# L1 attention: the q/k transpose moves from TensorE to the DRAM block exchange, with projection one unit earlier and new buffer counts

A Trainium2 kernel in Tile, reviewed for correctness before it was run.

## The reference

~~~python
import numpy as np
import jax
import jax.numpy as jnp
def _softmax(x, axis=-1):
    return jax.nn.softmax(x, axis=axis)
def _gelu(x):
    return jax.nn.gelu(x, approximate=True)
def _silu(x):
    return jax.nn.silu(x)
def _sigmoid(x):
    return jax.nn.sigmoid(x)
def _layernorm(x, axis=-1, eps=1e-05):
    m = jnp.mean(x, axis=axis, keepdims=True)
    v = jnp.var(x, axis=axis, keepdims=True)
    return (x - m) / jnp.sqrt(v + eps)
def _scatter_add(tgt, idx, src, axis=0):
    return tgt.at[idx].add(src)
def _segment_sum(src, seg, n):
    return jax.ops.segment_sum(src, seg, n)
kernel_name = 'mk_adaln_ffn_d2_seqx_r8_d34ab4'
def setup_inputs(seed: int=0):
    np.random.seed(seed)
    _w = jnp.asarray
    def _rec_inputs():
        import jax
        import jax.numpy as jnp
        _rk = jax.random.key(seed)
        x = -0.000125 + 0.9999 * jax.random.normal(jax.random.fold_in(_rk, 1), (8, 128, 512), jnp.float32)
        _lenS = 128 - jax.random.randint(jax.random.fold_in(_rk, 7), (8,), 0, max(1, 128 // 4) + 1, jnp.int32)
        _lenS2 = 128 - jax.random.randint(jax.random.fold_in(_rk, 8), (8,), 0, max(1, 128 // 4) + 1, jnp.int32)
        itok_B_3_7 = jax.random.randint(jax.random.fold_in(_rk, 11), (8,), 3, 8, jnp.int32)
        itok_Bx16_0_63 = jax.random.randint(jax.random.fold_in(_rk, 12), (8, 16), 0, 64, jnp.int32)
        itok_B_207_1644 = jax.random.randint(jax.random.fold_in(_rk, 13), (8,), 207, 1645, jnp.int32)
        return (x, itok_B_3_7, itok_Bx16_0_63, itok_B_207_1644)
    x, itok_B_3_7, itok_Bx16_0_63, itok_B_207_1644 = _rec_inputs()
    def _L0_cond_setup():
        import jax, jax.numpy as jnp
        import numpy as np
        MAX_LORAS, OUT, IN = (8, 512, 512)
        B, S = (4, 256)
        key = jax.random.key(seed)
        k1, k2, k3 = jax.random.split(key, 3)
        x = jax.random.normal(k1, (B, S, IN), dtype=jnp.float32)
        weight = jax.random.normal(k2, (MAX_LORAS, OUT, IN), dtype=jnp.float32) * 0.02
        adapter_ids = jax.random.randint(k3, (B,), 0, MAX_LORAS, dtype=jnp.int32)
        return {'x': x, 'weight': weight, 'adapter_ids': adapter_ids}
    _L0_cond_all = _L0_cond_setup()
    _L0_cond_in = {k: v for k, v in _L0_cond_all.items() if k in ('weight',)}
    del _L0_cond_all
    def _L0_ffn_setup():
        import jax, jax.numpy as jnp
        import numpy as np
        B, S, D_IN, D_OUT = (2, 256, 512, 512)
        E, K, R = (8, 2, 16)
        SCALING = 32.0 / 16.0
        key = jax.random.key(seed)
        ks = jax.random.split(key, 6)
        x = jax.random.normal(ks[0], (B, S, D_IN), dtype=jnp.float32)
        gate_w = jax.random.normal(ks[1], (E, D_IN), dtype=jnp.float32) * 0.02
        base_w = jax.random.normal(ks[2], (D_OUT, D_IN), dtype=jnp.float32) * 0.02
        base_b = jax.random.normal(ks[3], (D_OUT,), dtype=jnp.float32) * 0.02
        lora_A = jax.random.normal(ks[4], (E, R, D_IN), dtype=jnp.float32) * 0.02
        lora_B = jax.random.normal(ks[5], (E, D_OUT, R), dtype=jnp.float32) * 0.02
        return {'x': x, 'gate_w': gate_w, 'base_w': base_w, 'base_b': base_b, 'lora_A': lora_A, 'lora_B': lora_B}
    _L0_ffn_all = _L0_ffn_setup()
    _L0_ffn_in = {k: v for k, v in _L0_ffn_all.items() if k in ('gate_w', 'base_w', 'base_b', 'lora_A', 'lora_B')}
    del _L0_ffn_all
    def _L1_cond_setup():
        import jax, jax.numpy as jnp
        import numpy as np
        B, S, HID = (4, 128, 512)
        D, HQ, HK = (128, 32, 8)
        PAGES, PSIZE, NPP = (64, 32, 16)
        THETA = 10000.0
        EPS = 1e-06
        SCALE = 1.0 / float(np.sqrt(D))
        def _rmsnorm(t, w):
            var = jnp.mean(t * t, axis=-1, keepdims=True)
            return t * jax.lax.rsqrt(var + EPS) * w
        def _rope(t, pos):
            inv_freq = 1.0 / THETA ** (jnp.arange(0, D, 2, dtype=jnp.float32) / D)
            freqs = pos[..., None].astype(jnp.float32) * inv_freq
            cos = jnp.cos(freqs)[:, :, None, :]
            sin = jnp.sin(freqs)[:, :, None, :]
            t1, t2 = (t[..., :D // 2], t[..., D // 2:])
            return jnp.concatenate([t1 * cos - t2 * sin, t2 * cos + t1 * sin], axis=-1)
        key = jax.random.key(seed)
        ks = jax.random.split(key, 10)
        x = jax.random.normal(ks[0], (B, S, HID), jnp.float32)
        Wq = jax.random.normal(ks[1], (HQ * D, HID), jnp.float32) * 0.02
        Wk = jax.random.normal(ks[2], (HK * D, HID), jnp.float32) * 0.02
        Wv = jax.random.normal(ks[3], (HK * D, HID), jnp.float32) * 0.02
        Wo = jax.random.normal(ks[4], (HID, HQ * D), jnp.float32) * 0.02
        q_norm_w = jax.random.uniform(ks[5], (D,), jnp.float32)
        k_norm_w = jax.random.uniform(ks[6], (D,), jnp.float32)
        k_cache = jax.random.normal(ks[7], (PAGES, PSIZE, HK, D), jnp.float32)
        v_cache = jax.random.normal(ks[8], (PAGES, PSIZE, HK, D), jnp.float32)
        block_table = jnp.arange(B * NPP, dtype=jnp.int32).reshape(B, NPP)
        cache_seqlens = jax.random.randint(ks[9], (B,), 0, 475).astype(jnp.int32)
        return dict(x=x, Wq=Wq, Wk=Wk, Wv=Wv, Wo=Wo, q_norm_w=q_norm_w, k_norm_w=k_norm_w, k_cache=k_cache, v_cache=v_cache, block_table=block_table, cache_seqlens=cache_seqlens)
    _L1_cond_all = _L1_cond_setup()
    _L1_cond_in = {k: v for k, v in _L1_cond_all.items() if k in ('Wq', 'Wk', 'Wv', 'Wo', 'q_norm_w', 'k_norm_w', 'k_cache', 'v_cache')}
    del _L1_cond_all
    def _L1_ffn_setup():
        import jax, jax.numpy as jnp
        import numpy as np
        IN_F = 512
        OUT_F = 512
        RANK = 8
        NUM_EXPERTS = 64
        TOP_K = 16
        ROUTER_DIM = 16
        ALPHA = 32
        SCALING = ALPHA / TOP_K
        BOTTLENECK = NUM_EXPERTS * RANK
        key = jax.random.key(seed)
        ks = jax.random.split(key, 5)
        x = jax.random.normal(ks[0], (4, 512, IN_F), dtype=jnp.float32)
        bound_a = float(np.sqrt(6.0 / IN_F))
        A_w = jax.random.uniform(ks[1], (BOTTLENECK, IN_F), jnp.float32, -bound_a, bound_a)
        B_w = jax.random.normal(ks[2], (OUT_F, BOTTLENECK), dtype=jnp.float32) * 0.02
        Wq_w = jax.random.normal(ks[3], (ROUTER_DIM, IN_F), dtype=jnp.float32) * 0.02
        keys = jax.random.normal(ks[4], (NUM_EXPERTS, ROUTER_DIM), dtype=jnp.float32) * 0.01
        return {'x': x, 'A_w': A_w, 'B_w': B_w, 'Wq_w': Wq_w, 'keys': keys}
    _L1_ffn_all = _L1_ffn_setup()
    _L1_ffn_in = {k: v for k, v in _L1_ffn_all.items() if k in ('A_w', 'B_w', 'Wq_w', 'keys')}
    del _L1_ffn_all
    return {'x': x, 'itok_B_3_7': itok_B_3_7, 'itok_Bx16_0_63': itok_Bx16_0_63, 'itok_B_207_1644': itok_B_207_1644, 'L0_cond_weight': _L0_cond_in['weight'], 'L0_ffn_gate_w': _L0_ffn_in['gate_w'], 'L0_ffn_base_w': _L0_ffn_in['base_w'], 'L0_ffn_base_b': _L0_ffn_in['base_b'], 'L0_ffn_lora_A': _L0_ffn_in['lora_A'], 'L0_ffn_lora_B': _L0_ffn_in['lora_B'], 'L1_cond_Wq': _L1_cond_in['Wq'], 'L1_cond_Wk': _L1_cond_in['Wk'], 'L1_cond_Wv': _L1_cond_in['Wv'], 'L1_cond_Wo': _L1_cond_in['Wo'], 'L1_cond_q_norm_w': _L1_cond_in['q_norm_w'], 'L1_cond_k_norm_w': _L1_cond_in['k_norm_w'], 'L1_cond_k_cache': _L1_cond_in['k_cache'], 'L1_cond_v_cache': _L1_cond_in['v_cache'], 'L1_ffn_A_w': _L1_ffn_in['A_w'], 'L1_ffn_B_w': _L1_ffn_in['B_w'], 'L1_ffn_Wq_w': _L1_ffn_in['Wq_w'], 'L1_ffn_keys': _L1_ffn_in['keys']}
def reference(x, itok_B_3_7, itok_Bx16_0_63, itok_B_207_1644, L0_cond_weight, L0_ffn_gate_w, L0_ffn_base_w, L0_ffn_base_b, L0_ffn_lora_A, L0_ffn_lora_B, L1_cond_Wq, L1_cond_Wk, L1_cond_Wv, L1_cond_Wo, L1_cond_q_norm_w, L1_cond_k_norm_w, L1_cond_k_cache, L1_cond_v_cache, L1_ffn_A_w, L1_ffn_B_w, L1_ffn_Wq_w, L1_ffn_keys):
    import jax
    import jax.numpy as jnp
    def _L0_cond_ref(x, weight, adapter_ids):
        import jax, jax.numpy as jnp
        import numpy as np
        MAX_LORAS, OUT, IN = (8, 512, 512)
        B, S = (4, 256)
        w = weight[adapter_ids]
        return jnp.einsum('bsi,boi->bso', x, w)
    def _L0_ffn_ref(x, gate_w, base_w, base_b, lora_A, lora_B):
        import jax, jax.numpy as jnp
        import numpy as np
        B, S, D_IN, D_OUT = (2, 256, 512, 512)
        E, K, R = (8, 2, 16)
        SCALING = 32.0 / 16.0
        gate_logits = jnp.einsum('bsd,ed->bse', x, gate_w)
        weights, selected = jax.lax.top_k(gate_logits, K)
        weights = jax.nn.softmax(weights.astype(jnp.float32), axis=2).astype(x.dtype)
        result = jnp.einsum('bsd,od->bso', x, base_w) + base_b
        w_full = jnp.sum(jax.nn.one_hot(selected, E, dtype=x.dtype) * weights[..., None], axis=2)
        low = jnp.einsum('bsd,erd->ebsr', x, lora_A)
        lora_out = jnp.einsum('ebsr,eor,bse->bso', low, lora_B, w_full)
        result = result + SCALING * lora_out
        return result
    def _L1_cond_ref(x, Wq, Wk, Wv, Wo, q_norm_w, k_norm_w, k_cache, v_cache, block_table, cache_seqlens):
        import jax, jax.numpy as jnp
        import numpy as np
        B, S, HID = (4, 128, 512)
        D, HQ, HK = (128, 32, 8)
        PAGES, PSIZE, NPP = (64, 32, 16)
        THETA = 10000.0
        EPS = 1e-06
        SCALE = 1.0 / float(np.sqrt(D))
        def _rmsnorm(t, w):
            var = jnp.mean(t * t, axis=-1, keepdims=True)
            return t * jax.lax.rsqrt(var + EPS) * w
        def _rope(t, pos):
            inv_freq = 1.0 / THETA ** (jnp.arange(0, D, 2, dtype=jnp.float32) / D)
            freqs = pos[..., None].astype(jnp.float32) * inv_freq
            cos = jnp.cos(freqs)[:, :, None, :]
            sin = jnp.sin(freqs)[:, :, None, :]
            t1, t2 = (t[..., :D // 2], t[..., D // 2:])
            return jnp.concatenate([t1 * cos - t2 * sin, t2 * cos + t1 * sin], axis=-1)
        bsz, seqlen, _ = x.shape
        q = jnp.einsum('bsd,ed->bse', x, Wq).reshape(bsz, seqlen, HQ, D)
        k = jnp.einsum('bsd,ed->bse', x, Wk).reshape(bsz, seqlen, HK, D)
        v = jnp.einsum('bsd,ed->bse', x, Wv).reshape(bsz, seqlen, HK, D)
        q = _rmsnorm(q, q_norm_w)
        k = _rmsnorm(k, k_norm_w)
        pos = cache_seqlens[:, None] + jnp.arange(seqlen)[None, :]
        q = _rope(q, pos)
        k = _rope(k, pos)
        L = NPP * PSIZE
        kc = k_cache[block_table].reshape(bsz, L, HK, D)
        vc = v_cache[block_table].reshape(bsz, L, HK, D)
        k_all = jnp.concatenate([kc, k], axis=1)
        v_all = jnp.concatenate([vc, v], axis=1)
        valid_c = jnp.arange(L)[None, :] < cache_seqlens[:, None]
        valid = jnp.concatenate([valid_c, jnp.ones((bsz, seqlen), dtype=bool)], axis=1)
        rep = HQ // HK
        k_all = jnp.repeat(k_all, rep, axis=2)
        v_all = jnp.repeat(v_all, rep, axis=2)
        scores = jnp.einsum('bqhd,bkhd->bhqk', q, k_all) * SCALE
        scores = jnp.where(valid[:, None, None, :], scores, -1e+30)
        probs = jax.nn.softmax(scores, axis=-1)
        o = jnp.einsum('bhqk,bkhd->bqhd', probs, v_all)
        o = o.reshape(bsz, seqlen, HQ * D)
        return jnp.einsum('bse,de->bsd', o, Wo)
    def _L1_ffn_ref(x, A_w, B_w, Wq_w, keys):
        import jax, jax.numpy as jnp
        import numpy as np
        IN_F = 512
        OUT_F = 512
        RANK = 8
        NUM_EXPERTS = 64
        TOP_K = 16
        ROUTER_DIM = 16
        ALPHA = 32
        SCALING = ALPHA / TOP_K
        BOTTLENECK = NUM_EXPERTS * RANK
        q = jnp.einsum('bsd,rd->bsr', x, Wq_w)
        scores = jnp.einsum('bsr,er->bse', q, keys)
        top_vals, top_idx = jax.lax.top_k(scores, TOP_K)
        top_w = jax.nn.softmax(top_vals, axis=-1)
        gate = jnp.sum(jax.nn.one_hot(top_idx, NUM_EXPERTS, dtype=top_w.dtype) * top_w[..., None], axis=-2)
        z = jnp.einsum('bsd,nd->bsn', x, A_w)
        z = z.reshape(*z.shape[:-1], NUM_EXPERTS, RANK)
        z_gated = (z * gate[..., None]).reshape(*z.shape[:-2], BOTTLENECK)
        out = jnp.einsum('bsn,on->bso', z_gated, B_w) * SCALING
        return out
    x = x + _L0_ffn_ref(_L0_cond_ref(x, L0_cond_weight, itok_B_3_7), L0_ffn_gate_w, L0_ffn_base_w, L0_ffn_base_b, L0_ffn_lora_A, L0_ffn_lora_B)
    x = x + _L1_ffn_ref(_L1_cond_ref(x, L1_cond_Wq, L1_cond_Wk, L1_cond_Wv, L1_cond_Wo, L1_cond_q_norm_w, L1_cond_k_norm_w, L1_cond_k_cache, L1_cond_v_cache, itok_Bx16_0_63, itok_B_207_1644), L1_ffn_A_w, L1_ffn_B_w, L1_ffn_Wq_w, L1_ffn_keys)
    return x
_drawn_inputs = setup_inputs
def setup_inputs(seed=0):
    import zlib
    import numpy as np
    out = dict(_drawn_inputs(seed))
    spreads = {}
    factors = {'L0_ffn_gate_w': 2.886,
     'L0_ffn_base_b': 3.072,
     'L1_cond_Wq': 8.0,
     'L1_cond_Wk': 8.0,
     'L1_cond_Wv': 8.0,
     'L1_cond_Wo': 8.0,
     'L1_cond_q_norm_w': 8.0,
     'L1_cond_k_norm_w': 8.0,
     'L1_cond_k_cache': 8.0,
     'L1_cond_v_cache': 8.0,
     'L1_ffn_A_w': 8.0,
     'L1_ffn_B_w': 8.0,
     'L1_ffn_Wq_w': 8.0,
     'L1_ffn_keys': 8.0}
    for name, (base, spread) in spreads.items():
        noise = np.random.default_rng([zlib.crc32(name.encode()), seed]).standard_normal(out[name].shape)
        drawn = base * np.exp(spread * noise) if base else spread * noise
        out[name] = jnp.asarray(drawn.astype(out[name].dtype))
    for name, factor in factors.items():
        out[name] = (out[name] * factor).astype(out[name].dtype)
    return out
~~~

## The kernel before

This version passed the check below.

~~~python
from contextlib import ExitStack
import concourse.bass as bass
import concourse.tile as tile
from concourse import mybir
from concourse.bass import ds
from concourse.masks import make_identity
from concourse._compat import with_exitstack
F32 = mybir.dt.float32
I32 = mybir.dt.int32
AF = mybir.ActivationFunctionType
ALU = mybir.AluOpType
AX = mybir.AxisListType
PSUM = bass.MemoryType.PSUM
P = 128
B = 8
S = 128
DM = 512
NC = DM // P
E0, K0, R0 = 8, 2, 16
SC0 = 2.0
D = 128
HKV, REP = 8, 4
NH = REP + 1
PAGES, PSIZE, NPP = 64, 32, 16
L = NPP * PSIZE
LC = L // P
NK = L + S
GH = HKV // 2
QD = P // 32
EPS = 1e-6
SCALE = D ** -0.5
E1, R1, RD = 64, 8, 16
SC1 = 2.0
BIG = 3.0e38
MASKED = 1.0e30
PI = 3.141592653589793
PI_LOW = 3.1415925
INV_2PI = 0.15915494309189535
ROUND = 12582912.0
C1 = 6.28125
C2 = 0.0019340515136718750
C3 = 2.0 * PI - C1 - C2
@with_exitstack
def adaln_ffn_kernel(
    ctx: ExitStack,
    tc: tile.TileContext,
    x: bass.AP,
    lora_ids: bass.AP,
    pages: bass.AP,
    lens: bass.AP,
    w0: bass.AP,
    base_w: bass.AP,
    base_b: bass.AP,
    gate_low: bass.AP,
    lora_b: bass.AP,
    wqkv: bass.AP,
    wo: bass.AP,
    norm_w: bass.AP,
    kc: bass.AP,
    vc: bass.AP,
    aw: bass.AP,
    bw: bass.AP,
    wr: bass.AP,
    keys: bass.AP,
    inv_freq: bass.AP,
    out: bass.AP,
):
    nc = tc.nc
    ctx.enter_context(tc.manual_schedule(engines={mybir.EngineType.SP}))
    const = ctx.enter_context(tc.tile_pool(name="const", bufs=1))
    keep = ctx.enter_context(tc.tile_pool(name="keep", bufs=1))
    wp = ctx.enter_context(tc.tile_pool(name="wp", bufs=GH))
    kvp = ctx.enter_context(tc.tile_pool(name="kvp", bufs=2))
    ids = const.tile([1, B], I32, name="ids")
    nc.sync.dma_start(out=ids, in_=lora_ids)
    pg = const.tile([1, B * NPP], I32, name="pg")
    nc.sync.dma_start(out=pg, in_=pages)
    ident = const.tile([P, P], F32, name="ident")
    make_identity(nc, ident)
    half_pi = const.tile([P, 1], F32, name="half_pi")
    nc.gpsimd.memset(half_pi, PI / 2)
    mhalf = const.tile([P, NH], F32, name="mhalf")
    nc.gpsimd.memset(mhalf, -0.5)
    nw = const.tile([P, 2, D], F32, name="nw")
    nc.gpsimd.dma_start(
        out=nw, in_=norm_w.rearrange("o (t d) -> o t d", t=2).to_broadcast([P, 2, D])
    )
    nc.vector.tensor_scalar_mul(nw[:, 0, :], nw[:, 0, :], -SCALE)
    kidx = const.tile([P, NK], F32, name="kidx")
    nc.gpsimd.memset(kidx[:, L:], -BIG)
    lenf = const.tile([P, B], F32, name="lenf")
    cos = const.tile([P, B, D // 2], F32, name="cos")
    sin = const.tile([P, B, D // 2], F32, name="sin")
    x1T = keep.tile([P, B, NC, S], F32, name="x1T")
    yp = ctx.enter_context(tc.tile_pool(name="yp", bufs=3))
    dram = ctx.enter_context(tc.tile_pool(name="dram", bufs=1, space=bass.MemoryType.DRAM))
    y_d = [dram.tile([P, DM], F32, name=f"yd_{b}") for b in range(B)]
    ya_t = {}
    def load_y(st):
        t = yp.tile([P, DM], F32, tag="ya", name=f"ya_{st}")
        nc.sync.dma_start(out=t, in_=y_d[st % B])
        ya_t[st] = t
    wq_t, wo_t = {}, {}
    def load_q(g, eng):
        t = wp.tile([P, NC, (REP + 2) * D], F32, tag="wqkv", name=f"wqkv_{g}")
        eng.dma_start(out=t, in_=wqkv[g].rearrange("(c p) n -> p c n", p=P))
        wq_t[g] = t
    def load_o(g, eng):
        t = wp.tile([P, REP, DM], F32, tag="wo", name=f"wo_{g}")
        eng.dma_start(out=t, in_=wo[g].rearrange("h p n -> p h n"))
        wo_t[g] = t
    kv_t = {}
    def gather(step, first=0, end=NPP):
        hf, b = divmod(step, B)
        if first == 0:
            kv_t[step] = (
                kvp.tile([P, NPP, GH, PSIZE], F32, tag="kt", name=f"kt_{step}"),
                kvp.tile([P, LC, GH * D], F32, tag="vt", name=f"vt_{step}"),
            )
        kt, vt = kv_t[step]
        per = P // PSIZE
        for j in range(first, end):
            at = b * NPP + j
            page = nc.sync.value_load(pg[0:1, at : at + 1], min_val=0, max_val=PAGES - 1)
            nc.sync.dma_start(
                out=kt[:, j, :, :].rearrange("p g t -> p (g t)"),
                in_=kc[hf, ds(page, 1)].rearrange("o p f -> p (o f)"),
            )
            r0 = (j % per) * PSIZE
            nc.sync.dma_start(
                out=vt[r0 : r0 + PSIZE, j // per, :],
                in_=vc[hf, ds(page, 1)].rearrange("o p f -> p (o f)"),
            )
    with ExitStack() as l0:
        w0p = l0.enter_context(tc.tile_pool(name="w0p", bufs=1))
        p2 = l0.enter_context(tc.tile_pool(name="l0_2", bufs=2))
        sm = l0.enter_context(tc.tile_pool(name="l0_s", bufs=3))
        ps = l0.enter_context(tc.tile_pool(name="l0_ps", bufs=2, space=PSUM))
        loaded = {}
        def l0_load(b):
            xb = p2.tile([P, DM], F32, tag="xb", name=f"xb_{b}")
            nc.sync.dma_start(out=xb, in_=x[b])
            wt = p2.tile([P, NC, DM], F32, tag="wt", name=f"wt_{b}")
            a = nc.sync.value_load(ids[0:1, b : b + 1], min_val=0, max_val=E0 - 1)
            nc.sync.dma_start(
                out=wt, in_=w0[ds(a, 1)].rearrange("o (c p) n -> p (o c) n", p=P)
            )
            loaded[b] = (xb, wt)
        l0_load(0)
        glw = w0p.tile([P, NC, E0 + E0 * R0], F32, name="glw")
        nc.scalar.dma_start(out=glw, in_=gate_low.rearrange("(c p) n -> p c n", p=P))
        bww = w0p.tile([P, NC, DM], F32, name="bww")
        nc.scalar.dma_start(out=bww, in_=base_w.rearrange("(c p) n -> p c n", p=P))
        lb = w0p.tile([P, DM], F32, name="lb")
        nc.scalar.dma_start(out=lb, in_=lora_b)
        bias = w0p.tile([P, DM], F32, name="bias")
        nc.scalar.dma_start(out=bias, in_=base_b.to_broadcast([P, DM]))
        l0_load(1)
        nc.gpsimd.iota(
            kidx[:, :L],
            pattern=[[1, L]],
            base=0,
            channel_multiplier=0,
            allow_small_or_imprecise_dtypes=True,
        )
        pf = w0p.tile([P, 1], F32, name="pf")
        nc.gpsimd.iota(
            pf,
            pattern=[[0, 1]],
            base=0,
            channel_multiplier=1,
            allow_small_or_imprecise_dtypes=True,
        )
        leni = w0p.tile([P, B], I32, name="leni")
        nc.gpsimd.dma_start(out=leni, in_=lens.to_broadcast([P, B]))
        nc.vector.tensor_copy(lenf, leni)
        pos = w0p.tile([P, B], F32, name="pos")
        nc.vector.tensor_scalar(pos, lenf, pf, None, ALU.add)
        fr = w0p.tile([P, D // 2], F32, name="fr")
        nc.gpsimd.dma_start(out=fr, in_=inv_freq.to_broadcast([P, D // 2]))
        ang = w0p.tile([P, B, D // 2], F32, name="ang")
        kk = w0p.tile([P, B, D // 2], F32, name="kk")
        nc.vector.tensor_tensor(
            ang,
            pos.unsqueeze(2).to_broadcast([P, B, D // 2]),
            fr.unsqueeze(1).to_broadcast([P, B, D // 2]),
            ALU.mult,
        )
        nc.vector.tensor_scalar(kk, ang, INV_2PI, ROUND, ALU.mult, ALU.add)
        nc.vector.tensor_scalar(kk, kk, ROUND, None, ALU.subtract)
        for part in (C1, C2, C3):
            nc.vector.scalar_tensor_tensor(ang, kk, -part, ang, ALU.mult, ALU.add)
        nc.vector.tensor_scalar(ang, ang, PI_LOW, -PI_LOW, ALU.min, ALU.max)
        nc.vector.scalar_tensor_tensor(kk, ang, -1.0, ang, ALU.mult, ALU.max)
        nc.scalar.activation(sin, ang, AF.Sin)
        nc.scalar.activation(cos, kk, AF.Sin, bias=half_pi, scale=-1.0)
        state = {}
        def l0_first(b):
            xb, wt = loaded.pop(b)
            tp = ps.tile([P, NC, S], F32, tag="tp", name=f"xtp_{b}")
            for c in range(NC):
                nc.tensor.transpose(tp[:, c, :], xb[:, c * P : (c + 1) * P], ident)
            xT = p2.tile([P, NC, S], F32, tag="xT", name=f"xT_{b}")
            nc.scalar.copy(xT, tp)
            xbb = p2.tile([P, DM], F32, tag="xbb", name=f"xbb_{b}")
            nc.gpsimd.tensor_tensor(xbb, xb, bias, ALU.add)
            cp = ps.tile([P, NC, S], F32, tag="cp", name=f"cp_{b}")
            for o in range(NC):
                for c in range(NC):
                    nc.tensor.matmul(
                        out=cp[:, o, :],
                        lhsT=wt[:, c, o * P : (o + 1) * P],
                        rhs=xT[:, c, :],
                        start=(c == 0),
                        stop=(c == NC - 1),
                    )
            cT = p2.tile([P, NC, S], F32, tag="cT", name=f"cT_{b}")
            nc.vector.tensor_copy(cT, cp)
            gl = ps.tile([P, E0 + E0 * R0], F32, tag="gl", name=f"gl_{b}")
            for c in range(NC):
                nc.tensor.matmul(
                    out=gl, lhsT=cT[:, c, :], rhs=glw[:, c, :], start=(c == 0), stop=(c == NC - 1)
                )
            bp = ps.tile([P, DM], F32, tag="bp", name=f"bp_{b}")
            for c in range(NC):
                nc.tensor.matmul(
                    out=bp, lhsT=cT[:, c, :], rhs=bww[:, c, :], start=(c == 0), stop=False
                )
            lg = sm.tile([P, E0 + 8], F32, tag="lg", name=f"lg_{b}")
            nc.gpsimd.memset(lg[:, E0:], BIG)
            nc.vector.tensor_copy(lg[:, :E0], gl[:, :E0])
            top = sm.tile([P, 8], F32, tag="top", name=f"top_{b}")
            nc.vector.max(out=top, in_=lg[:, :E0])
            nv = sm.tile([P, 1], F32, tag="nv", name=f"nv_{b}")
            nc.vector.tensor_scalar_mul(nv, top[:, 0:1], -1.0)
            nc.vector.memset(top[:, K0:], BIG)
            rep = sm.tile([P, E0 + 8], F32, tag="rep", name=f"rep_{b}")
            nc.vector.match_replace(out=rep, in_to_replace=top, in_values=lg, imm_value=-BIG)
            ex = sm.tile([P, E0], F32, tag="ex", name=f"ex_{b}")
            nc.scalar.activation(ex, lg[:, :E0], AF.Exp, bias=nv)
            wf = sm.tile([P, E0], F32, tag="wf", name=f"wf_{b}")
            nc.vector.tensor_tensor(wf, rep[:, :E0], lg[:, :E0], ALU.not_equal)
            nc.vector.tensor_tensor(wf, wf, ex, ALU.mult)
            den = sm.tile([P, 1], F32, tag="den", name=f"den_{b}")
            nc.vector.reduce_sum(den, wf, axis=AX.X)
            nc.vector.reciprocal(den, den)
            nc.vector.tensor_scalar(wf, wf, den, SC0, ALU.mult, ALU.mult)
            low = p2.tile([P, E0, R0], F32, tag="low", name=f"low_{b}")
            nc.vector.tensor_tensor(
                low,
                gl[:, E0:].rearrange("p (e r) -> p e r", e=E0),
                wf.unsqueeze(2).to_broadcast([P, E0, R0]),
                ALU.mult,
            )
            state[b] = (bp, low, xbb)
        def l0_second(b):
            bp, low, xbb = state.pop(b)
            tp = ps.tile([P, NC, S], F32, tag="tp", name=f"ltp_{b}")
            nc.tensor.transpose(tp[:, 0, :], low.rearrange("p e r -> p (e r)"), ident)
            lowT = p2.tile([P, S], F32, tag="lowT", name=f"lowT_{b}")
            nc.scalar.copy(lowT, tp[:, 0, :])
            nc.tensor.matmul(out=bp, lhsT=lowT, rhs=lb, start=False, stop=True)
            x1 = p2.tile([P, DM], F32, tag="x1", name=f"x1_{b}")
            nc.vector.tensor_tensor(x1, bp, xbb, ALU.add)
            state[b] = x1
        def l0_third(b):
            x1 = state.pop(b)
            tp = ps.tile([P, NC, S], F32, tag="tp", name=f"x1tp_{b}")
            for c in range(NC):
                nc.tensor.transpose(tp[:, c, :], x1[:, c * P : (c + 1) * P], ident)
            nc.scalar.copy(x1T[:, b], tp)
        for t in range(B + 2):
            if t < B:
                l0_first(t)
                if t + 2 < B:
                    l0_load(t + 2)
                elif t + 2 == B:
                    gather(0)
                if t == 0:
                    load_q(0, nc.gpsimd)
                    load_o(0, nc.gpsimd)
                elif t == 2:
                    load_q(1, nc.gpsimd)
                    load_o(1, nc.gpsimd)
            if 1 <= t < B + 1:
                l0_second(t - 1)
            if t >= 2:
                l0_third(t - 2)
        for g in range(2, GH):
            load_q(g, nc.gpsimd)
            load_o(g, nc.gpsimd)
    with ExitStack() as l1:
        l1.enter_context(
            tc.manual_schedule(
                engines={
                    mybir.EngineType.PE,
                    mybir.EngineType.DVE,
                    mybir.EngineType.Activation,
                    mybir.EngineType.Pool,
                }
            )
        )
        wk1 = l1.enter_context(tc.tile_pool(name="l1_1", bufs=1))
        wk2 = l1.enter_context(tc.tile_pool(name="l1_2", bufs=2))
        pp = l1.enter_context(tc.tile_pool(name="l1_p", bufs=4))
        sm = l1.enter_context(tc.tile_pool(name="l1_s", bufs=4))
        dram_x = l1.enter_context(
            tc.tile_pool(name="dram_x", bufs=2, space=bass.MemoryType.DRAM)
        )
        ps_s = l1.enter_context(tc.tile_pool(name="ps_s", bufs=2, space=PSUM))
        ps_1 = l1.enter_context(tc.tile_pool(name="ps_1", bufs=1, space=PSUM))
        units = [(st, st // B * GH + j) for st in range(2 * B) for j in range(GH)]
        NU = len(units)
        q_t, kv_ps, rs_t, qk_t, qkT_t, vn_t = {}, {}, {}, {}, {}, {}
        p_t, pb_t, pT_t, den_t, o_t, oT_t, y_t = {}, {}, {}, {}, {}, {}, {}
        mask_t, tab_t, px_t = {}, {}, {}
        def make_step(st):
            b = st % B
            m = wk2.tile([P, NK], F32, tag="mask", name=f"mask_{st}")
            nc.vector.tensor_scalar(m, kidx, lenf[:, b : b + 1], MASKED, ALU.is_ge, ALU.mult)
            mask_t[st] = m
            t = wk2.tile([P, 2, 4, D // 2], F32, tag="tab", name=f"tab_{st}")
            nwv = nw.rearrange("p i (t d) -> p (i t) d", t=2)
            for i, f in enumerate((cos, sin)):
                nc.gpsimd.tensor_tensor(
                    t[:, i], nwv, f[:, b, :].unsqueeze(1).to_broadcast([P, 4, D // 2]), ALU.mult
                )
            tab_t[st] = t
        def project_q(u):
            st, g = units[u]
            q = ps_1.tile([P, REP * D], F32, tag="q", name=f"q_{u}")
            for c in range(NC):
                nc.tensor.matmul(
                    out=q,
                    lhsT=x1T[:, st % B, c, :],
                    rhs=wq_t[g][:, c, : REP * D],
                    start=(c == 0),
                    stop=(c == NC - 1),
                )
            q_t[u] = q
        def project_kv(u):
            st, g = units[u]
            kv = ps_1.tile([P, 2 * D], F32, tag="kv", name=f"kv_{u}")
            for c in range(NC):
                nc.tensor.matmul(
                    out=kv,
                    lhsT=x1T[:, st % B, c, :],
                    rhs=wq_t[g][:, c, REP * D :],
                    start=(c == 0),
                    stop=(c == NC - 1),
                )
            kv_ps[u] = kv
        def norms(u):
            q, kv = q_t[u], kv_ps[u]
            ss = sm.tile([P, NH], F32, tag="ss", name=f"ss_{u}")
            sq = wk1.tile([P, D], F32, tag="sq", name=f"sq_{u}")
            for h in range(NH):
                src = q[:, h * D : (h + 1) * D] if h < REP else kv[:, :D]
                nc.scalar.activation(sq, src, AF.Square, accum_out=ss[:, h : h + 1])
            vn = wk2.tile([P, D], F32, tag="vn", name=f"vn_{u}", bufs=4)
            nc.scalar.copy(vn, kv[:, D:])
            vn_t[u] = vn
            nc.gpsimd.tensor_scalar(ss, ss, 1.0 / D, EPS, ALU.mult, ALU.add)
            rs = sm.tile([P, NH], F32, tag="rs", name=f"rs_{u}")
            nc.gpsimd.tensor_tensor(rs, ss, mhalf, ALU.pow)
            rs_t[u] = rs
        def rotate(u):
            st, g = units[u]
            q, kv, rs, tab = q_t.pop(u), kv_ps.pop(u), rs_t[u], tab_t[st]
            ca = wk1.tile([P, NH, 2, D // 2], F32, tag="ca", name=f"ca_{u}")
            sa = wk1.tile([P, NH, 2, D // 2], F32, tag="sa", name=f"sa_{u}")
            for i, o in enumerate((ca, sa)):
                ov = o.rearrange("p h t d -> p h (t d)")
                tv = tab[:, i].rearrange("p (i t) d -> p i (t d)", t=2)
                nc.vector.tensor_tensor(
                    ov[:, :REP, :],
                    q.rearrange("p (h d) -> p h d", h=REP),
                    tv[:, 0:1, :].to_broadcast([P, REP, D]),
                    ALU.mult,
                )
            for i, o in enumerate((ca, sa)):
                ov = o.rearrange("p h t d -> p h (t d)")
                tv = tab[:, i].rearrange("p (i t) d -> p i (t d)", t=2)
                nc.vector.scalar_tensor_tensor(
                    ov[:, REP, :], kv[:, :D], rs[:, REP:NH], tv[:, 1, :], ALU.mult, ALU.mult
                )
            nc.vector.tensor_tensor(ca[:, :, 0, :], ca[:, :, 0, :], sa[:, :, 1, :], ALU.subtract)
            nc.vector.tensor_tensor(ca[:, :, 1, :], ca[:, :, 1, :], sa[:, :, 0, :], ALU.add)
            qk_t[u] = ca
        def transpose_qk(u):
            qk = qk_t.pop(u)
            t = ps_s.tile([P, 2 * 512], F32, tag="s", name=f"tq_{u}")
            for h in range(NH):
                nc.tensor.transpose(
                    t[:, h * S : (h + 1) * S], qk[:, h].rearrange("p t d -> p (t d)"), ident
                )
            qkT = wk2.tile([P, NH, S], F32, tag="qkT", name=f"qkT_{u}")
            nc.scalar.copy(qkT.rearrange("p h s -> p (h s)"), t[:, : NH * S])
            qkT_t[u] = qkT
        s_t = {}
        def scores(u, h):
            st, g = units[u]
            kt, _ = kv_t[st]
            qkT = qkT_t[u]
            s = ps_s.tile([P, 2 * 512], F32, tag="s", name=f"s_{u}_{h}")
            nc.tensor.matmul(
                out=s[:, :L], lhsT=qkT[:, h, :], rhs=kt[:, :, g % GH, :], start=True, stop=True
            )
            nc.tensor.matmul(
                out=s[:, L:NK], lhsT=qkT[:, h, :], rhs=qkT[:, REP, :], start=True, stop=True
            )
            s_t[u, h] = s
        def mask_exp(u, h):
            st, g = units[u]
            p = pp.tile([P, NK], F32, tag="p", name=f"p_{u}_{h}")
            low = sm.tile([P, 1], F32, tag="low", name=f"low_{u}_{h}")
            nc.vector.tensor_tensor_reduce(
                out=p,
                in0=s_t.pop((u, h))[:, :NK],
                in1=mask_t[st],
                scale=rs_t[u][:, h : h + 1],
                scalar=BIG,
                op0=ALU.add,
                op1=ALU.min,
                accum_out=low,
            )
            den = sm.tile([P, 1], F32, tag="den", name=f"den_{u}_{h}")
            nc.scalar.activation(p, p, AF.Exp, bias=low, scale=-1.0, accum_out=den)
            p_t[u, h], den_t[u, h] = p, den
        def normalize(u, h):
            den = den_t.pop((u, h))
            nc.vector.reciprocal(den, den)
            nc.gpsimd.tensor_scalar(p_t[u, h], p_t[u, h], den, 1.0, ALU.mult, ALU.mult)
        def blocks(u, h):
            if h == 0:
                pb_t[u] = wk1.tile([P, QD, REP * (LC + 1) * 32], F32, tag="pb", name=f"pb_{u}")
            w = (LC + 1) * 32
            nc.vector.transpose(
                pb_t[u][:, :, h * w : (h + 1) * w].rearrange("p i (j a) -> p j i a", a=32),
                p_t.pop((u, h)).rearrange("p (j i a) -> p j i a", i=QD, a=32),
            )
        def exchange_out(u):
            pb = pb_t.pop(u)
            w = REP * (LC + 1) * 32
            m = dram_x.tile([QD, 32, QD, w], F32, tag="px", name=f"px_{u}")
            for i in range(QD):
                nc.sync.dma_start(
                    out=m[:, :, i, :].rearrange("k b f -> b k f"), in_=pb[i * 32 : (i + 1) * 32]
                )
            px_t[u] = m
        def exchange_in(u):
            pT = wk2.tile([P, QD, REP * (LC + 1) * 32], F32, tag="pT", name=f"pT_{u}")
            nc.sync.dma_start(out=pT, in_=px_t.pop(u).rearrange("k b i f -> (k b) i f"))
            pT_t[u] = pT
        def values(u):
            st, g = units[u]
            _, vt = kv_t[st]
            j = g % GH
            pT = pT_t.pop(u).rearrange("p i (h j a) -> p j i h a", h=REP, a=32)
            o = ps_1.tile([P, REP * S], F32, tag="o", name=f"o_{u}")
            for c in range(LC + 1):
                nc.tensor.matmul(
                    out=o,
                    lhsT=vt[:, c, j * D : (j + 1) * D] if c < LC else vn_t.pop(u),
                    rhs=pT[:, c],
                    start=(c == 0),
                    stop=(c == LC),
                )
            o_t[u] = o
        def evict_o(u):
            oT = wk1.tile([P, REP, S], F32, tag="oT", name=f"oT_{u}")
            nc.scalar.copy(
                oT.rearrange("p h (i a) -> p h i a", a=32),
                o_t.pop(u).rearrange("p (i h a) -> p h i a", i=QD, h=REP),
            )
            oT_t[u] = oT
        def output(u, h):
            st, g = units[u]
            if h == 0:
                y_t[u] = ps_1.tile([P, DM], F32, tag="y", name=f"y_{u}")
            nc.tensor.matmul(
                out=y_t[u],
                lhsT=oT_t[u][:, h, :],
                rhs=wo_t[g][:, h, :],
                start=(h == 0),
                stop=(h == REP - 1),
            )
        def add_output(u):
            st, g = units[u]
            y = y_t.pop(u)
            if g == 0:
                ya_t[st] = yp.tile([P, DM], F32, tag="ya", name=f"ya_{st}")
                nc.vector.tensor_copy(ya_t[st], y)
            else:
                nc.vector.tensor_tensor(ya_t[st], y, ya_t[st], ALU.add)
            if g % GH == GH - 1 and st < 2 * B - 3:
                nc.sync.dma_start(out=y_d[st % B], in_=ya_t.pop(st))
            del oT_t[u]
        def iteration(u):
            on = lambda v: 0 <= v < NU
            if on(u):
                st, k = units[u][0], units[u][1] % GH
                if k > 0 and st + 1 < 2 * B:
                    gather(st + 1, (0, 0, 6, 11)[k], (0, 6, 11, NPP)[k])
            if on(u + 2) and units[u + 2][1] % GH == 0:
                make_step(units[u + 2][0])
            if on(u - 1) and units[u - 1][1] == GH:
                load_y(units[u - 1][0])
            if on(u - 2):
                evict_o(u - 2)
            for h in range(REP):
                if on(u):
                    scores(u, h)
                    mask_exp(u, h)
                    if h > 0:
                        normalize(u, h - 1)
                    if h > 1:
                        blocks(u, h - 2)
                if on(u - 2):
                    output(u - 2, h)
            if on(u - 2):
                add_output(u - 2)
            if on(u + 1):
                transpose_qk(u + 1)
            if on(u):
                normalize(u, REP - 1)
                blocks(u, REP - 2)
                blocks(u, REP - 1)
                exchange_out(u)
            if on(u + 2):
                project_q(u + 2)
                project_kv(u + 2)
                norms(u + 2)
                rotate(u + 2)
                if units[u + 2][0] == B - 1:
                    load_q(units[u + 2][1] + GH, nc.sync)
            if on(u - 1):
                values(u - 1)
            if on(u - 2) and units[u - 2][0] == B - 1:
                load_o(units[u - 2][1] + GH, nc.sync)
            if on(u):
                exchange_in(u)
        for u in range(-2, NU + 2):
            iteration(u)
    with ExitStack() as l2:
        fw = l2.enter_context(tc.tile_pool(name="fw", bufs=1))
        p2 = l2.enter_context(tc.tile_pool(name="f_2", bufs=2))
        sm = l2.enter_context(tc.tile_pool(name="f_s", bufs=3))
        ps = l2.enter_context(tc.tile_pool(name="f_ps", bufs=2, space=PSUM))
        awt = wp.tile([P, NC, DM], F32, tag="wo", name="awt")
        nc.sync.dma_start(out=awt, in_=aw.rearrange("(c p) n -> p c n", p=P))
        bwt = wp.tile([P, NC, DM], F32, tag="wo", name="bwt")
        nc.sync.dma_start(out=bwt, in_=bw.rearrange("(c p) n -> p c n", p=P))
        wrt = fw.tile([P, NC, RD], F32, name="wrt")
        nc.sync.dma_start(out=wrt, in_=wr.rearrange("(c p) n -> p c n", p=P))
        kyt = fw.tile([RD, E1], F32, name="kyt")
        nc.sync.dma_start(out=kyt, in_=keys)
        state = {}
        def f_load(b):
            if b < B - 3:
                load_y(B + b)
        def f_first(b):
            yb = ya_t.pop(B + b)
            tp = ps.tile([P, NC, S], F32, tag="tp", name=f"ytp_{b}")
            for c in range(NC):
                nc.tensor.transpose(tp[:, c, :], yb[:, c * P : (c + 1) * P], ident)
            yT = p2.tile([P, NC, S], F32, tag="yT", name=f"yT_{b}")
            nc.scalar.copy(yT, tp)
            rq = ps.tile([RD, S], F32, tag="r", name=f"rq_{b}")
            for c in range(NC):
                nc.tensor.matmul(
                    out=rq, lhsT=wrt[:, c, :], rhs=yT[:, c, :], start=(c == 0), stop=(c == NC - 1)
                )
            rqs = sm.tile([RD, S], F32, tag="rqs", name=f"rqs_{b}")
            nc.vector.tensor_copy(rqs, rq)
            z = ps.tile([P, DM], F32, tag="z", name=f"z_{b}")
            for c in range(NC):
                nc.tensor.matmul(
                    out=z, lhsT=yT[:, c, :], rhs=awt[:, c, :], start=(c == 0), stop=(c == NC - 1)
                )
            sp = ps.tile([P, E1], F32, tag="r", name=f"sp_{b}")
            nc.tensor.matmul(out=sp, lhsT=rqs, rhs=kyt, start=True, stop=True)
            sc = sm.tile([P, E1], F32, tag="sc", name=f"sc_{b}")
            nc.vector.tensor_copy(sc, sp)
            top = sm.tile([P, 8], F32, tag="top", name=f"ftop_{b}")
            nc.vector.max(out=top, in_=sc)
            nv = sm.tile([P, 1], F32, tag="nv", name=f"fnv_{b}")
            nc.vector.tensor_scalar_mul(nv, top[:, 0:1], -1.0)
            r1 = sm.tile([P, E1], F32, tag="r1", name=f"r1_{b}")
            nc.vector.match_replace(out=r1, in_to_replace=top, in_values=sc, imm_value=-BIG)
            top2 = sm.tile([P, 8], F32, tag="top2", name=f"ftop2_{b}")
            nc.vector.max(out=top2, in_=r1)
            r2 = sm.tile([P, E1], F32, tag="r2", name=f"r2_{b}")
            nc.vector.match_replace(out=r2, in_to_replace=top2, in_values=r1, imm_value=-BIG)
            ex = sm.tile([P, E1], F32, tag="ex", name=f"fex_{b}")
            nc.scalar.activation(ex, sc, AF.Exp, bias=nv)
            wf = sm.tile([P, E1], F32, tag="wf", name=f"fwf_{b}")
            nc.vector.tensor_tensor(wf, r2, sc, ALU.not_equal)
            nc.vector.tensor_tensor(wf, wf, ex, ALU.mult)
            den = sm.tile([P, 1], F32, tag="den", name=f"fden_{b}")
            nc.vector.reduce_sum(den, wf, axis=AX.X)
            nc.vector.reciprocal(den, den)
            nc.vector.tensor_scalar(wf, wf, den, SC1, ALU.mult, ALU.mult)
            zg = p2.tile([P, E1, R1], F32, tag="zg", name=f"zg_{b}")
            nc.vector.tensor_tensor(
                zg,
                z.rearrange("p (e r) -> p e r", e=E1),
                wf.unsqueeze(2).to_broadcast([P, E1, R1]),
                ALU.mult,
            )
            state[b] = zg
        def f_second(b):
            zg = state.pop(b).rearrange("p e r -> p (e r)")
            tp = ps.tile([P, NC, S], F32, tag="tp", name=f"ztp_{b}")
            for c in range(NC):
                nc.tensor.transpose(tp[:, c, :], zg[:, c * P : (c + 1) * P], ident)
            zT = p2.tile([P, NC, S], F32, tag="zT", name=f"zT_{b}")
            nc.scalar.copy(zT, tp)
            xp = ps.tile([P, DM], F32, tag="tp", name=f"xp_{b}")
            for c in range(NC):
                nc.tensor.transpose(xp[:, c * P : (c + 1) * P], x1T[:, b, c, :], ident)
            x1 = p2.tile([P, DM], F32, tag="x1", name=f"fx1_{b}")
            nc.scalar.copy(x1, xp)
            op = ps.tile([P, DM], F32, tag="o", name=f"op_{b}")
            for c in range(NC):
                nc.tensor.matmul(
                    out=op, lhsT=zT[:, c, :], rhs=bwt[:, c, :], start=(c == 0), stop=(c == NC - 1)
                )
            ot = p2.tile([P, DM], F32, tag="ot", name=f"ot_{b}")
            nc.vector.tensor_tensor(ot, op, x1, ALU.add)
            nc.sync.dma_start(out=out[b], in_=ot)
        order = [B - 3, B - 2, B - 1] + list(range(B - 3))
        for t in range(B + 1):
            if t + 3 < B:
                f_load(order[t + 3])
            if t < B:
                f_first(order[t])
            if t > 0:
                f_second(order[t - 1])
def kernel(
    x,
    itok_B_3_7,
    itok_Bx16_0_63,
    itok_B_207_1644,
    L0_cond_weight,
    L0_ffn_gate_w,
    L0_ffn_base_w,
    L0_ffn_base_b,
    L0_ffn_lora_A,
    L0_ffn_lora_B,
    L1_cond_Wq,
    L1_cond_Wk,
    L1_cond_Wv,
    L1_cond_Wo,
    L1_cond_q_norm_w,
    L1_cond_k_norm_w,
    L1_cond_k_cache,
    L1_cond_v_cache,
    L1_ffn_A_w,
    L1_ffn_B_w,
    L1_ffn_Wq_w,
    L1_ffn_keys,
):
    import numpy as np
    import concourse.bacc as bacc
    from concourse.bass_utils import run_bass_kernel_spmd
    wq = L1_cond_Wq.reshape(HKV, REP * D, DM)
    wk = L1_cond_Wk.reshape(HKV, D, DM)
    wv = L1_cond_Wv.reshape(HKV, D, DM)
    arrays = {
        "x": x,
        "lora_ids": itok_B_3_7.reshape(1, B),
        "pages": itok_Bx16_0_63.reshape(1, B * NPP),
        "lens": itok_B_207_1644.reshape(1, B),
        "w0": L0_cond_weight.transpose(0, 2, 1),
        "base_w": L0_ffn_base_w.T,
        "base_b": L0_ffn_base_b.reshape(1, DM),
        "gate_low": np.concatenate([L0_ffn_gate_w, L0_ffn_lora_A.reshape(E0 * R0, DM)]).T,
        "lora_b": L0_ffn_lora_B.transpose(0, 2, 1).reshape(E0 * R0, DM),
        "wqkv": np.concatenate([wq, wk, wv], axis=1).transpose(0, 2, 1),
        "wo": L1_cond_Wo.T.reshape(HKV, REP, D, DM),
        "norm_w": np.concatenate([L1_cond_q_norm_w, L1_cond_k_norm_w]).reshape(1, 2 * D),
        "kc": L1_cond_k_cache.reshape(PAGES, PSIZE, 2, GH, D)
        .transpose(2, 0, 4, 3, 1)
        .reshape(2, PAGES, D, GH * PSIZE),
        "vc": L1_cond_v_cache.reshape(PAGES, PSIZE, 2, GH * D).transpose(2, 0, 1, 3),
        "aw": L1_ffn_A_w.T,
        "bw": L1_ffn_B_w.T,
        "wr": L1_ffn_Wq_w.T,
        "keys": L1_ffn_keys.T,
        "inv_freq": (
            np.float32(1.0)
            / np.float32(10000.0) ** (np.arange(0, D, 2, dtype=np.float32) / np.float32(D))
        ).reshape(1, D // 2),
    }
    arrays = {f"in_{k}": np.ascontiguousarray(v) for k, v in arrays.items()}
    nc = bacc.Bacc("TRN2", target_bir_lowering=False, num_devices=1)
    args = [
        nc.dram_tensor(k, v.shape, mybir.dt.from_np(v.dtype), kind="ExternalInput").ap()
        for k, v in arrays.items()
    ]
    args.append(nc.dram_tensor("out_x", (B, S, DM), F32, kind="ExternalOutput").ap())
    with tile.TileContext(nc) as tc:
        adaln_ffn_kernel(tc, *args)
    return run_bass_kernel_spmd(nc, [arrays], core_ids=[0]).results[0]["out_x"]
~~~

## The change

The change takes the steady-state q/k transposes off TensorE and PSUM. From unit 3 on, the rotated q/k of unit u+2 is transposed in 32x32 blocks on VectorE into extra columns of unit u's `pb`. It then rides the same DRAM exchange as the probabilities and lands as `qkT` in a token-major `[P, S, NH]` layout. Units 0 to 2 still go through TensorE, projection runs three units ahead, and the mask, `vn` and small-tile buffer counts are adjusted to fit.

~~~diff
--- before.py
+++ after.py
@@ -26,8 +26,10 @@
 LC = L // P
 NK = L + S
 GH = HKV // 2
 QD = P // 32
+PW = REP * (LC + 1) * 32
+XW = PW + NH * 32
 EPS = 1e-6
 SCALE = D ** -0.5
 E1, R1, RD = 64, 8, 16
 SC1 = 2.0
@@ -302,9 +304,9 @@
         )
         wk1 = l1.enter_context(tc.tile_pool(name="l1_1", bufs=1))
         wk2 = l1.enter_context(tc.tile_pool(name="l1_2", bufs=2))
         pp = l1.enter_context(tc.tile_pool(name="l1_p", bufs=4))
-        sm = l1.enter_context(tc.tile_pool(name="l1_s", bufs=4))
+        sm = l1.enter_context(tc.tile_pool(name="l1_s", bufs=5))
         dram_x = l1.enter_context(
             tc.tile_pool(name="dram_x", bufs=2, space=bass.MemoryType.DRAM)
         )
         ps_s = l1.enter_context(tc.tile_pool(name="ps_s", bufs=2, space=PSUM))
@@ -313,13 +315,15 @@
         NU = len(units)
         q_t, kv_ps, rs_t, qk_t, qkT_t, vn_t = {}, {}, {}, {}, {}, {}
         p_t, pb_t, pT_t, den_t, o_t, oT_t, y_t = {}, {}, {}, {}, {}, {}, {}
         mask_t, tab_t, px_t = {}, {}, {}
-        def make_step(st):
+        def make_mask(st):
             b = st % B
-            m = wk2.tile([P, NK], F32, tag="mask", name=f"mask_{st}")
+            m = wk1.tile([P, NK], F32, tag="mask", name=f"mask_{st}")
             nc.vector.tensor_scalar(m, kidx, lenf[:, b : b + 1], MASKED, ALU.is_ge, ALU.mult)
             mask_t[st] = m
+        def make_tables(st):
+            b = st % B
             t = wk2.tile([P, 2, 4, D // 2], F32, tag="tab", name=f"tab_{st}")
             nwv = nw.rearrange("p i (t d) -> p (i t) d", t=2)
             for i, f in enumerate((cos, sin)):
                 nc.gpsimd.tensor_tensor(
@@ -327,9 +331,9 @@
                 )
             tab_t[st] = t
         def project_q(u):
             st, g = units[u]
-            q = ps_1.tile([P, REP * D], F32, tag="q", name=f"q_{u}")
+            q = ps_1.tile([P, REP * D], F32, tag="o" if u == 1 else "q", name=f"q_{u}")
             for c in range(NC):
                 nc.tensor.matmul(
                     out=q,
                     lhsT=x1T[:, st % B, c, :],
@@ -339,9 +343,9 @@
                 )
             q_t[u] = q
         def project_kv(u):
             st, g = units[u]
-            kv = ps_1.tile([P, 2 * D], F32, tag="kv", name=f"kv_{u}")
+            kv = ps_1.tile([P, 2 * D], F32, tag="y" if u == 1 else "kv", name=f"kv_{u}")
             for c in range(NC):
                 nc.tensor.matmul(
                     out=kv,
                     lhsT=x1T[:, st % B, c, :],
@@ -356,9 +360,9 @@
             sq = wk1.tile([P, D], F32, tag="sq", name=f"sq_{u}")
             for h in range(NH):
                 src = q[:, h * D : (h + 1) * D] if h < REP else kv[:, :D]
                 nc.scalar.activation(sq, src, AF.Square, accum_out=ss[:, h : h + 1])
-            vn = wk2.tile([P, D], F32, tag="vn", name=f"vn_{u}", bufs=4)
+            vn = wk2.tile([P, D], F32, tag="vn", name=f"vn_{u}", bufs=5)
             nc.scalar.copy(vn, kv[:, D:])
             vn_t[u] = vn
             nc.gpsimd.tensor_scalar(ss, ss, 1.0 / D, EPS, ALU.mult, ALU.add)
             rs = sm.tile([P, NH], F32, tag="rs", name=f"rs_{u}")
@@ -393,22 +397,34 @@
             for h in range(NH):
                 nc.tensor.transpose(
                     t[:, h * S : (h + 1) * S], qk[:, h].rearrange("p t d -> p (t d)"), ident
                 )
-            qkT = wk2.tile([P, NH, S], F32, tag="qkT", name=f"qkT_{u}")
-            nc.scalar.copy(qkT.rearrange("p h s -> p (h s)"), t[:, : NH * S])
+            qkT = wk2.tile([P, S, NH], F32, tag="qkT", name=f"qkT_{u}")
+            nc.scalar.copy(
+                qkT.rearrange("p s h -> p h s"),
+                t[:, : NH * S].rearrange("p (h s) -> p h s", h=NH),
+            )
             qkT_t[u] = qkT
+        def new_pb(u):
+            pb_t[u] = wk1.tile([P, QD, XW], F32, tag="pb", name=f"pb_{u}")
+        def blocks_qk(u, w):
+            nc.vector.transpose(
+                pb_t[w][:, :, PW:].rearrange("p i (a h) -> p h i a", a=32),
+                qk_t.pop(u).rearrange("p h t d -> p h (t d)").rearrange(
+                    "p h (i a) -> p h i a", a=32
+                ),
+            )
         s_t = {}
         def scores(u, h):
             st, g = units[u]
             kt, _ = kv_t[st]
             qkT = qkT_t[u]
             s = ps_s.tile([P, 2 * 512], F32, tag="s", name=f"s_{u}_{h}")
             nc.tensor.matmul(
-                out=s[:, :L], lhsT=qkT[:, h, :], rhs=kt[:, :, g % GH, :], start=True, stop=True
+                out=s[:, :L], lhsT=qkT[:, :, h], rhs=kt[:, :, g % GH, :], start=True, stop=True
             )
             nc.tensor.matmul(
-                out=s[:, L:NK], lhsT=qkT[:, h, :], rhs=qkT[:, REP, :], start=True, stop=True
+                out=s[:, L:NK], lhsT=qkT[:, :, h], rhs=qkT[:, :, REP], start=True, stop=True
             )
             s_t[u, h] = s
         def mask_exp(u, h):
             st, g = units[u]
@@ -431,27 +447,33 @@
             den = den_t.pop((u, h))
             nc.vector.reciprocal(den, den)
             nc.gpsimd.tensor_scalar(p_t[u, h], p_t[u, h], den, 1.0, ALU.mult, ALU.mult)
         def blocks(u, h):
-            if h == 0:
-                pb_t[u] = wk1.tile([P, QD, REP * (LC + 1) * 32], F32, tag="pb", name=f"pb_{u}")
             w = (LC + 1) * 32
             nc.vector.transpose(
                 pb_t[u][:, :, h * w : (h + 1) * w].rearrange("p i (j a) -> p j i a", a=32),
                 p_t.pop((u, h)).rearrange("p (j i a) -> p j i a", i=QD, a=32),
             )
         def exchange_out(u):
             pb = pb_t.pop(u)
-            w = REP * (LC + 1) * 32
-            m = dram_x.tile([QD, 32, QD, w], F32, tag="px", name=f"px_{u}")
+            m = dram_x.tile([QD, 32, QD, XW], F32, tag="px", name=f"px_{u}")
+            w = XW if u + 2 < NU else PW
             for i in range(QD):
                 nc.sync.dma_start(
-                    out=m[:, :, i, :].rearrange("k b f -> b k f"), in_=pb[i * 32 : (i + 1) * 32]
+                    out=m[:, :, i, :w].rearrange("k b f -> b k f"),
+                    in_=pb[i * 32 : (i + 1) * 32, :, :w],
                 )
             px_t[u] = m
         def exchange_in(u):
-            pT = wk2.tile([P, QD, REP * (LC + 1) * 32], F32, tag="pT", name=f"pT_{u}")
-            nc.sync.dma_start(out=pT, in_=px_t.pop(u).rearrange("k b i f -> (k b) i f"))
+            m = px_t.pop(u).rearrange("k b i f -> (k b) i f")
+            if u + 2 in range(3, NU):
+                qkT = wk2.tile([P, S, NH], F32, tag="qkT", name=f"qkT_{u + 2}")
+                nc.sync.dma_start(
+                    out=qkT.rearrange("p (i a) h -> p i (a h)", i=QD), in_=m[:, :, PW:]
+                )
+                qkT_t[u + 2] = qkT
+            pT = wk2.tile([P, QD, PW], F32, tag="pT", name=f"pT_{u}")
+            nc.sync.dma_start(out=pT, in_=m[:, :, :PW])
             pT_t[u] = pT
         def values(u):
             st, g = units[u]
             _, vt = kv_t[st]
@@ -501,10 +523,10 @@
             if on(u):
                 st, k = units[u][0], units[u][1] % GH
                 if k > 0 and st + 1 < 2 * B:
                     gather(st + 1, (0, 0, 6, 11)[k], (0, 6, 11, NPP)[k])
-            if on(u + 2) and units[u + 2][1] % GH == 0:
-                make_step(units[u + 2][0])
+            if on(u + 3) and units[u + 3][1] % GH == 0:
+                make_tables(units[u + 3][0])
             if on(u - 1) and units[u - 1][1] == GH:
                 load_y(units[u - 1][0])
             if on(u - 2):
                 evict_o(u - 2)
@@ -513,35 +535,41 @@
                     scores(u, h)
                     mask_exp(u, h)
                     if h > 0:
                         normalize(u, h - 1)
+                    if h == 2:
+                        new_pb(u)
+                        if 3 <= u + 2 < NU:
+                            blocks_qk(u + 2, u)
                     if h > 1:
                         blocks(u, h - 2)
                 if on(u - 2):
                     output(u - 2, h)
             if on(u - 2):
                 add_output(u - 2)
-            if on(u + 1):
-                transpose_qk(u + 1)
+            if on(u + 1) and units[u + 1][1] % GH == 0:
+                make_mask(units[u + 1][0])
+            if u + 2 in (0, 1, 2):
+                transpose_qk(u + 2)
             if on(u):
                 normalize(u, REP - 1)
                 blocks(u, REP - 2)
                 blocks(u, REP - 1)
                 exchange_out(u)
-            if on(u + 2):
-                project_q(u + 2)
-                project_kv(u + 2)
-                norms(u + 2)
-                rotate(u + 2)
-                if units[u + 2][0] == B - 1:
-                    load_q(units[u + 2][1] + GH, nc.sync)
+            if on(u + 3):
+                project_q(u + 3)
+                project_kv(u + 3)
+                norms(u + 3)
+                rotate(u + 3)
+                if units[u + 3][0] == B - 1:
+                    load_q(units[u + 3][1] + GH, nc.sync)
             if on(u - 1):
                 values(u - 1)
             if on(u - 2) and units[u - 2][0] == B - 1:
                 load_o(units[u - 2][1] + GH, nc.sync)
             if on(u):
                 exchange_in(u)
-        for u in range(-2, NU + 2):
+        for u in range(-3, NU + 2):
             iteration(u)
     with ExitStack() as l2:
         fw = l2.enter_context(tc.tile_pool(name="fw", bufs=1))
         p2 = l2.enter_context(tc.tile_pool(name="f_2", bufs=2))
~~~

## The check

The check is the build for the chip, then a run in the instruction-level simulator with its race detector on. The run must end, and the outputs must be finite and agree with the reference within bounds. The ways it can end:

A. it passes
B. a data race: two accesses to the same memory (SBUF, PSUM or DRAM) that nothing orders, a PSUM bank conflict among them
C. a semaphore race: a wait that different increments can meet, or an increment or clear that is not ordered with a wait and can change what the wait sees
D. deadlock or hang: instructions wait on each other for ever, whether the build finds the cycle, the simulator stops, or the run times out
E. NaN or inf turns up in an output or on the way
F. wrong values: finite, but they differ from the reference by more than the check allows
G. a read of memory that was never written or still holds another tile's data, or an access out of bounds
H. the build refuses the kernel: no space, an operand or instruction that the hardware rules do not allow, or a check of the builder such as low-precision accumulation
I. the chip stops the program with an error

## The review, before the run

**`pb` and its extra columns (least trusted).** `pb` is now `[P, QD, XW]`, with PW = 4·5·32 = 640 and XW = 640 + 160 = 800. Columns 640..799 have one writer, `blocks_qk(u + 2, u)`, guarded by `if 3 <= u + 2 < NU`. Their reader is `exchange_out(u)`, which uses `w = XW if u + 2 < NU else PW`. The third place, `exchange_in`, uses `if u + 2 in range(3, NU)`.

- u = 1..61: written, sent and read.
- u = 62, 63: not written, and `w = PW`, so not sent.
- u = 0: u + 2 = 2, so `blocks_qk` is skipped because unit 2 goes through `transpose_qk`. But 2 < 64, so `w = XW`. The four DMAs of `exchange_out(0)` read `pb[i * 32 : (i + 1) * 32, :, :800]`, whose last 160 columns in every `QD` block nothing has written.

`pb_0` is the first tile of its tag. The L1 pools take over space released by the L0 pools. Persistent pools use about 146,048 B per partition, L0 reached about 58,700 B above that, and `l1_1` takes the first 23,040 B. The unwritten columns therefore sit on bytes that L0 weights and angle tables filled. The DMA reads another tile's bytes, or NaN where a gap was never written. `exchange_in(0)` takes only `m[:, :, :PW]`, so no result depends on them. The read itself is still illegal to the simulator.

**Layout of the new path.** `blocks_qk` gives `pb[32k+b, i, PW + a*NH + h] = qk[token 32k+a, h, dim 32i+b]`. The exchange swaps the partition quad with `i`, and `"p (i a) h -> p i (a h)"` lands it as `qkT[dim, token, h]`. This matches the `transpose_qk` copy and the `qkT[:, :, h]` slices. Safe. The innermost output step of 5 in the VectorE transpose is new, with the same dimension count as `blocks`.

**`qkT` (2 slots).** `qkT_{u+2}` is written in `exchange_in(u)`, after all `scores(u, h)`, which are the last readers of `qkT_u`. `qkT_2` is copied after `scores(0, 3)`. Safe.

**`ca` (1 slot).** `rotate(u+3)` follows `blocks_qk(u+2, u)` or `transpose_qk(u+2)` in the same iteration. Safe.

**`vn` (5).** Units u-1 to u+3 are live when `norms(u+3)` precedes `values(u-1)`, exactly five. `rs` needs three of its five. Safe.

**Mask (1 slot).** `make_mask` runs on VectorE after the old step's last `mask_exp`. Safe.

**`tab` (2).** Its old readers finish an iteration earlier. Safe.

**PSUM.** `ps_s` uses 2 × 2 banks, and `q`, `kv`, `o`, `y` one each, eight in all. Unit 1 borrows `o` and `y` in iteration -2. Their next users are `values(0)` in iteration 1 and `output(0)` in iteration 2. Safe.

**SP order.** `load_q` waits for `project_q`/`project_kv(u+3)` just issued, whose inputs need no later SP work. VectorE's wait for `pb` is met by `exchange_out(u-1)`, already queued. `gather`, `load_y` and `load_o` keep their positions. No cycle found.

**DRAM `px` (2 slots).** **DRAM `px`.** Both reads and all four writes are tracked tile accesses. Safe.

**SBUF space.** L1 goes from 65,536 to about 66,176 B. With the 146,048 B of persistent pools that is 212,224 B, against the about 208 KiB usable that the Trainium skill, "SBUF — State Buffer", gives. It fits with about 600 B spare, though this is tight.

**Numerics.** The same fp32 products are formed, and transposes and copies do not round. No change.

Chances: A 7%, B 2%, C 1%, D 2%, E 4%, F 2%, G 77%, H 4%, I 1%.

Forecast: G

## The result

The version read memory that it had not written, or went out of bounds.

~~~text
RuntimeError: Attempt to read data for sbuf tensor pb_0_1185 (id: 188) accessed memory that's potentially conflicting with
  - lb_133 (line 156, id: 21)
  - bias_135 (line 158, id: 22)
  - pf_151 (line 168, id: 25)
  - leni_153 (line 176, id: 26)
  - pos_156 (line 179, id: 27)
  - fr_158 (line 181, 
~~~

## The repair

A later version passed the same check. Against the failing version:

~~~diff
--- before.py
+++ after.py
@@ -456,7 +456,7 @@
         def exchange_out(u):
             pb = pb_t.pop(u)
             m = dram_x.tile([QD, 32, QD, XW], F32, tag="px", name=f"px_{u}")
-            w = XW if u + 2 < NU else PW
+            w = XW if u + 2 in range(3, NU) else PW
             for i in range(QD):
                 nc.sync.dma_start(
                     out=m[:, :, i, :w].rearrange("k b f -> b k f"),
@@ -538,7 +538,7 @@
                         normalize(u, h - 1)
                     if h == 2:
                         new_pb(u)
-                        if 3 <= u + 2 < NU:
+                        if u + 2 in range(3, NU):
                             blocks_qk(u + 2, u)
                     if h > 1:
                         blocks(u, h - 2)
~~~

## Which parts matter

Each of these was run through the same check:

- only the part of the repair at lines 459 to 459 (from `w = XW if u + 2 < NU else PW`) of the failing version: passed the check
- only the part of the repair at lines 541 to 541 (from `if 3 <= u + 2 < NU:`) of the failing version: read memory that it had not written, or went out of bounds, as before

## Why

The fault is a disagreement between the guards on the extra columns of `pb`. The tile is `[P, QD, XW]`. PW = REP·(LC + 1)·32 = 4·5·32 = 640 and XW = 640 + NH·32 = 800. Columns 640 to 799 of each of the four `QD` blocks have a single writer, `blocks_qk(u + 2, u)`, which targets `pb_t[w][:, :, PW:]`. It runs only under `if 3 <= u + 2 < NU:`, that is for u = 1 to 61.

The reader uses a wider guard: `w = XW if u + 2 < NU else PW`. It has no lower bound, so it also selects XW at u = 0.

At u = 0 the order is as follows. `new_pb(0)` makes the tile and `blocks_qk` is skipped, because 0 + 2 = 2 is below 3. Unit 2 gets its `qkT` from `transpose_qk`, called under `if u + 2 in (0, 1, 2):`. The four calls `blocks(0, 0)` to `blocks(0, 3)` fill only columns 0 to 639. Then `exchange_out(0)` issues DMAs that read `pb[i * 32 : (i + 1) * 32, :, :w]` with w = 800. In each partition that takes in 4 × 160 fp32 values that no instruction wrote into this tile.

The tool names the tensor as `pb_0_1185`, and the code names the tile `pb_{u}`, so this is u = 0. The conflicting tensors it lists, `lb`, `bias`, `pf`, `leni`, `pos` and `fr`, are all tiles of the L0 pool `w0p`. That pool is closed before the L1 pools open, and `pb_0` sits on bytes it released. Those bytes still count as belonging to the L0 tiles because `pb_0` never wrote them, and the simulator refuses the read.

The repair at line 459, `w = XW if u + 2 in range(3, NU) else PW`, gives the reader the writer's set:

- u = 0: 640 columns.
- u = 1 to 61: 800 columns.
- u = 62 and 63: 640 columns.

Each DMA then reads only columns written for that unit. With this line alone the version passed.

This is a cure and not a way around the check: the unwritten bytes are no longer read, and nothing needed them. The consumer in `exchange_in` already tested `if u + 2 in range(3, NU):`, so at u = 0 it takes only `m[:, :, :PW]`. The columns of `px_0` that are now never sent are never fetched either.

The change at line 541, from `if 3 <= u + 2 < NU:` to `if u + 2 in range(3, NU):`, tests the same integers. With it alone the read failed as before. It only makes the three guards look alike.

The message is cut off. It does not settle which of the four DMAs was refused first, nor the full list of L0 tiles under `pb_0`. Since the one-line repair passes the whole check, no other part of the change stands in the way of passing it.

## On a chip

Going by the code, only the checker should object: the DMAs would copy leftover L0 bytes into columns 640 to 799 of `px_0`, and `exchange_in(0)` reads only `m[:, :, :PW]`, so no output depends on them. The cost would be some wasted DMA traffic. No chip run is shown.

## The review in hindsight

The review named the fault, its trip and its letter before the run. The deciding step was to list three guards side by side for the same columns, the writer `if 3 <= u + 2 < NU`, the sender `XW if u + 2 < NU else PW` and the receiver `range(3, NU)`, and to evaluate each at both ends of the loop. At u = 0 this gave "`blocks_qk` is skipped because unit 2 goes through `transpose_qk`. But 2 < 64, so `w = XW`."

It also separated two questions that are easily merged. It saw that `exchange_in(0)` discards the extra columns, so the values are harmless, and still held that the read would be refused. Predicting that the bytes would be those of L0 weights and angle tables fits the tool's list of `lb`, `bias`, `pos` and `fr`.

The places it closed as safe, among them the SBUF space, the borrowed PSUM tags and the single-slot mask, are consistent with the one-line repair passing the whole check.

## What to carry to other kernels

When a buffer gains a region that only some loop trips fill, list the guards of its writer, its mover and its consumer, and evaluate each at the first and last trips. A prologue that takes another path is where a guard bounded on one side can go wrong. A DMA that reads SBUF bytes its tile never wrote, where an earlier tile's data still lies, is refused by the simulator even if the consumer throws those bytes away. Giving all the guards the same written condition makes a mismatch easy to see.
